# A change to a kernel

A Trainium2 kernel in Tile for eight cores. Each change is traced through the code before it is run; then its result is given, and at the end why.

## The inputs

From the reference program:

~~~python
kernel_name = 'mk_adj_ffn_d1_adj_r2_56a2d4'
~~~

The reference program's inputs, by name, type and shape, before any split over the cores:

~~~text
x: bfloat16 [8, 1024, 128]
adj: bfloat16 [8, 1024, 1024]
nodemask: bfloat16 [8, 1024]
L0_gnn_weight: bfloat16 [5, 128, 128]
L0_gnn_w_ih: bfloat16 [384, 128]
L0_gnn_w_hh: bfloat16 [384, 128]
L0_gnn_b_ih: bfloat16 [384]
L0_gnn_b_hh: bfloat16 [384]
L0_ffn_Wr: bfloat16 [128, 8]
L0_ffn_br: bfloat16 [8]
L0_ffn_W1: bfloat16 [8, 128, 256]
L0_ffn_b1: bfloat16 [8, 256]
L0_ffn_W2: bfloat16 [8, 256, 128]
L0_ffn_b2: bfloat16 [8, 128]
L0_ffn_gamma: bfloat16 [128]
L0_ffn_beta: bfloat16 [128]
~~~

## The kernel

This version passes the check below.

~~~python
import math
from concourse import bass, mybir
from concourse.kernels.custom_comms.operand import get_peer_info
from concourse.libnrt import PhysicalAddress, logical_to_physical_core_id
from concourse.masks import make_identity
ACT = mybir.ActivationFunctionType
ALU = mybir.AluOpType
AX = mybir.AxisListType
ENG = mybir.EngineType
BF = mybir.dt.bfloat16
F32 = mybir.dt.float32
U32 = mybir.dt.uint32
P = 128
N = 1024
NB = 8
NC = 4
CW = 256
E = 8
L = 5
CORES = [list(range(8))]
LN_EPS = 1e-5
EXP_LN_SET = "natural_log_exp_and_others"
ORDER = """
    ag.0A gr.0 r.0 a.31 ag.2V gz.0 z.0 hz.1 ag.1V a.03 gr.1 r.1 gz.1 t.0 zh.0V u.0 hr.2 z.1 t.1 a.23 gr.2
    a.13 zc.0 a.33 u.1 hr.3 nn.0 v.0 hz.2 r.2 zc.1 gz.2 ag.3A nn.1 h.0 z.2 m.0+ t.2 ms.0A+ hz.3 zh.1G v.1
    u.2 gr.3 hr.0+ gz.3 h.1 zh.2G r.3 a.02+ z.3 t.3 m.1+ zc.2 nn.2 ms.1A+ u.3 v.2 a.01+ zc.3 a.00+ nn.3 h.2
    v.3 zh.3G hz.0+ xp+ h.3 xa+ x+ ya+ hr.1+ a.10+ m.2+ ms.2A+ a.12+ a.11+ m.3+ a.20+ a.21+ ms.3A+ a.30+
    a.32+ a.22+
""".split()
FIRST = """
    ag.0A hr.1 cv.3 hr.0 hz.0 gr.0 ag.1A cv.2 gz.0 cv.1 gr.1 f.0 hz.1 r.0 gz.1 t.0 f.1 z.0 f.2 zh.0G f.3
    zc.0 r.1 u.0 t.1 z.1 u.1 zc.1 nn.0 nn.1 zh.1G hr.2 v.0 ag.2A h.0 v.1 h.1 ag.3A hr.3 gr.2 m.0+ hz.3 r.2
    gr.3 hz.2 ms.0V+ t.2 r.3 gz.2 t.3 gz.3 z.2 m.1+ u.2 xp+ z.3 zc.2 a.00+ hr.0+ zh.2G zh.3G ms.1A+ hr.1+
    a.10+ nn.2 a.12+ a.02+ u.3 v.2 nn.3 zc.3 h.2 a.11+ xa+ m.2+ hz.0+ ms.2A+ v.3 a.01+ h.3 x+ m.3+ ya+
    ms.3A+ a.21+ a.20+ a.30+ a.32+ a.22+
""".split()
LAST = """
    ag.0A ag.2V gr.0 a.31 r.0 ag.1V gz.0 z.0 t.0 hz.1 u.0 a.23 gr.1 zc.0 gz.1 a.33 r.1 t.1 zm.0V a.03 zh.0G
    hr.2 z.1 gr.2 nn.0 a.13 zc.1 hz.2 gz.2 r.2 ag.3A hr.3 gr.3 z.2 v.0 zx.0G u.1 t.2 hz.3 zh.1G h.0 zx.1G
    nn.1 gz.3 u.2 zm.1G zc.2 r.3 zh.2V t.3 zm.2G z.3 zc.3 u.3 v.1 zh.3V zx.2G nn.2 zx.3G ce.0 sq.01A sq.00A
    h.1 zm.3V nn.3 v.2 v.3 h.2 tl ce.1 h.3 sq.11V ce.2 sq.21A ce.3 sq.20A sq.10V sq.30V sq.31A
""".split()
def input_shard_spec():
    shard = ("core_a", "core_b", "hbm")
    return {
        "x": (shard, None, None),
        "adj": (shard, None, None),
        "nodemask": (shard, None),
    }
def chip_core(arm, rank):
    logical = arm.logical - arm.logical % 8 + rank
    return PhysicalAddress.from_phys(logical_to_physical_core_id(logical, arm.node_id_4), node_id=arm.node_id_4)
def send(nc, cc, arm, c, every, mine, out_v):
    rank = arm.logical % 8
    if rank:
        to = get_peer_info(arm.pa, chip_core(arm, 0))
        cc.remote_dma(
            every[:, rank, :], mine, remote_sem=cc.sems[c],
            pid=to.peer_pid, routing_id=to.peer_routing_id, dma_engine_mask=to.peer_dma_mask,
        )
        return
    cc.wait_entry_barrier(synchronizes=[every[:]])
    nc.sync.dma_start(out_v[c][:, 0], mine)
    inc = sum(bin(get_peer_info(chip_core(arm, r), arm.pa).peer_dma_mask).count("1") for r in range(1, 8))
    cc.wait_inc(cc.sems[c], inc, acquire=[every[:]])
    nc.sync.dma_start(out_v[c][:, 1:], every[:, 1:])
def kernel(tc, ins, outs):
    nc = tc.nc
    out = outs[0]
    mm = nc.tensor.matmul
    V = nc.vector
    S = nc.scalar
    G = nc.gpsimd
    with (
        tc.sbuf_pool(name="const", bufs=1) as const,
        tc.sbuf_pool(name="work", bufs=2) as work,
        tc.psum_pool(name="psum", bufs=1) as psum,
    ):
        def ps(tag, shape, dt=F32):
            return psum.tile(shape, dt, name="ps" + tag, tag=tag, bufs=2)
        S.preload_act_table_set(EXP_LN_SET)
        load = nc.sync.dma_start
        xs = [const.tile([P, 2, 2, P], BF, name=f"xs{u}") for u in range(2)]
        for u in range(2):
            load(xs[u][:], ins["x"][0].rearrange("(c p b) d -> p c b d", c=NC, b=2)[:, 2 * u : 2 * u + 2])
        pieces = [(b, b + 2, j, j + 1) for j in range(2) for b in range(0, NB, 2)]
        adj = [const.tile([P, hi - lo, (jh - jl) * 512], BF, name=f"adj{lo}{jl}") for lo, hi, jl, jh in pieces]
        amat = [const.tile([P, hi - lo, (jh - jl) * 512], BF, name=f"amat{lo}{jl}") for lo, hi, jl, jh in pieces]
        half = {
            (b, j): amat[i][:, b - lo, (j - jl) * 512 : (j - jl + 1) * 512]
            for i, (lo, hi, jl, jh) in enumerate(pieces) for b in range(lo, hi) for j in range(jl, jh)
        }
        adj_src = ins["adj"][0].rearrange("(b p) j -> p b j", p=P)
        def load_adj(i):
            lo, hi, jl, jh = pieces[i]
            load(adj[i][:], adj_src[:, lo:hi, jl * 512 : jh * 512])
        wg = [const.tile([P, P], BF, name=f"wg{l}") for l in range(L)]
        wih = const.tile([P, 3, P], BF, name="wih")
        whh = const.tile([P, 3, P], BF, name="whh")
        bias_rows = const.tile([6, P], BF, name="bias_rows")
        load(wg[0][:], ins["L0_gnn_weight"][0])
        load_adj(0)
        load(whh[:], ins["L0_gnn_w_hh"].rearrange("(p g) d -> p g d", g=3))
        load_adj(1)
        load(wih[:], ins["L0_gnn_w_ih"].rearrange("(p g) d -> p g d", g=3))
        load_adj(2)
        load_adj(3)
        load(bias_rows[0:3, :], ins["L0_gnn_b_ih"].rearrange("(g c) -> g c", c=P))
        load(bias_rows[3:6, :], ins["L0_gnn_b_hh"].rearrange("(g c) -> g c", c=P))
        for i in range(4, 8):
            load_adj(i)
        for l in range(1, L):
            load(wg[l][:], ins["L0_gnn_weight"][l])
        rows = const.tile([1, 2 * P + E], BF, name="rows")
        load(rows[:, 0:P], ins["L0_ffn_gamma"][:].unsqueeze(0))
        load(rows[:, P : 2 * P], ins["L0_ffn_beta"][:].unsqueeze(0))
        load(rows[:, 2 * P :], ins["L0_ffn_br"][:].unsqueeze(0))
        wr = const.tile([P, E], BF, name="wr")
        load(wr[:], ins["L0_ffn_Wr"][:, :])
        b1r = const.tile([E, 2, P], BF, name="b1r")
        load(b1r[:], ins["L0_ffn_b1"].rearrange("e (g f) -> e g f", f=P))
        b2r = const.tile([E, P], BF, name="b2r")
        load(b2r[:], ins["L0_ffn_b2"][:, :])
        maskT = const.tile([P, N], BF, name="maskT")
        load(maskT[:], ins["nodemask"][:, :].broadcast_to([P, N]))
        w1 = const.tile([P, E, 2 * P], BF, name="w1")
        load(w1[:], ins["L0_ffn_W1"].rearrange("e d f -> d e f"))
        w2 = const.tile([P, E, 2, P], BF, name="w2")
        load(w2[:], ins["L0_ffn_W2"].rearrange("e (g f) d -> f e g d", f=P))
        warm_src = const.tile([P, 512], BF, name="warm_src")
        V.memset(warm_src[:], 0.0)
        ident = const.tile([P, P], BF, name="ident")
        make_identity(nc, ident[:])
        cr = const.tile([P, P + E], BF, name="cr")
        eps = const.tile([P, 1], F32, name="eps")
        V.memset(eps[:], LN_EPS)
        ones_row = const.tile([1, P], BF, name="ones_row")
        V.memset(ones_row[:], 1.0)
        ones = const.tile([P, P], BF, name="ones")
        G.memset(ones[:], 1.0)
        neghalf = const.tile([P, 4], F32, name="neghalf")
        G.memset(neghalf[:], -0.5)
        iota = const.tile([E, 1], F32, name="iota")
        G.iota(iota[:], pattern=[[0, 1]], base=0, channel_multiplier=1, allow_small_or_imprecise_dtypes=True)
        xT = const.tile([P, NC, CW], BF, name="xT")
        hT = [work.tile([P, CW], BF, name=f"hT{c}") for c in range(NC)]
        wihT = const.tile([P, 3, P], BF, name="wihT")
        whhT = const.tile([P, 3, P], BF, name="whhT")
        bias = const.tile([P, 6], F32, name="bias")
        brz = const.tile([P, 2], F32, name="brz")
        b1T = const.tile([P, 2, E], F32, name="b1T")
        gb = const.tile([P, 2 * P], BF, name="gb")
        def warm(n, tag="M"):
            pw = ps(tag, [P, 512])
            for i in range(n):
                mm(pw[:], lhsT=warm_src[:, 0:P], rhs=warm_src[:], start=True, stop=True)
        late = []
        def late_weights():
            pc = ps("M", [P, 2 * E + E + 2 * P])
            for g in range(2):
                mm(pc[:, g * E : (g + 1) * E], lhsT=b1r[:, g, :], rhs=ident[0:E, 0:E], start=True, stop=True)
            mm(pc[:, 2 * E : 3 * E], lhsT=cr[:, 0:P], rhs=wr[:], start=True, stop=True)
            mm(pc[:, 3 * E :], lhsT=ones_row[:], rhs=rows[:, 0 : 2 * P], start=True, stop=True)
            late.append(pc)
        def late_weights_out():
            (pc,) = late
            S.copy(gb[:], pc[:, 3 * E :])
            S.copy(b1T[:].rearrange("p g e -> p (g e)"), pc[:, 0 : 2 * E])
            S.mul(cr[:, P:], pc[:, 2 * E : 3 * E], 1.0 / N)
        x1T = [const.tile([P, CW], BF, name=f"x1T{c}") for c in range(NC)]
        hm = [None] * NC
        mcols = [maskT[:, c * CW : (c + 1) * CW] for c in range(NC)]
        def message(l, c, h):
            pm = ps("M", [P, 2, P])
            for k in range(2):
                mm(pm[:, k, :], lhsT=h[:, k * P : (k + 1) * P], rhs=wg[l][:], start=True, stop=True)
            return pm
        def copy(engine, dst, src):
            if engine == "V":
                V.tensor_copy(dst, src)
            else:
                S.copy(dst, src)
        def message_out(engine, c, pm):
            ms = work.tile([P, 2, P], BF, name=f"ms{c}")
            copy(engine, ms[:], pm[:])
            return ms
        class Aggregate:
            def __init__(self):
                self.bank = [None, None]
                self.left = [16, 16]
            def add(self, q, c, ms, width=1, ks=(0, 1)):
                j = q // 2
                lo = q % 2 * CW
                if self.bank[j] is None:
                    self.bank[j] = ps("A", [P, 512])
                for k in ks:
                    self.left[j] -= width
                    mm(
                        self.bank[j][:, lo : lo + width * CW], lhsT=ms[:, k, :],
                        rhs=half[2 * c + k, j][:, lo : lo + width * CW],
                        start=(self.left[j] == 16 - width), stop=(self.left[j] == 0), skip_group_check=True,
                    )
            def out(self, engine, q):
                a = work.tile([P, CW], BF, name=f"ag{q}")
                copy(engine, a[:], self.bank[q // 2][:, q % 2 * CW : (q % 2 + 1) * CW])
                return a
        def gate_h(bank, g0, g1, h):
            mm(bank[:, 0, :], lhsT=whhT[:, g0, :], rhs=h[:], start=True, stop=False, skip_group_check=True)
            if g1 is not None:
                mm(bank[:, 1, :], lhsT=whhT[:, g1, :], rhs=h[:], start=False, stop=False, skip_group_check=True)
        def gate_i(bank, i, g, ag, stop):
            mm(bank[:, i, :], lhsT=wihT[:, g, :], rhs=ag[:], start=False, stop=stop, skip_group_check=True)
        def sig(name, src, g):
            r = work.tile([P, CW], BF, name=name)
            S.activation(r[:], src, ACT.Sigmoid, bias=brz[:, g : g + 1])
            return r
        def product(engine, name, a, b):
            o = work.tile([P, CW], BF, name=name)
            (V if engine == "V" else G).tensor_tensor(o[:], a, b, op=ALU.mult)
            return o
        def reset_term(c, prn, r):
            t = work.tile([P, CW], BF, name=f"t{c}")
            V.scalar_tensor_tensor(t[:], prn[:, 1, :], bias[:, 5:6], r[:], op0=ALU.add, op1=ALU.mult)
            return t
        def candidate(c, pzi, t):
            t2 = work.tile([P, CW], BF, name=f"t2{c}")
            V.tensor_tensor(t2[:], pzi[:, 1, :], t[:], op=ALU.add)
            return t2
        def tanh(c, t2):
            nn = work.tile([P, CW], BF, name=f"nn{c}")
            S.activation(nn[:], t2[:], ACT.Tanh, bias=bias[:, 2:3])
            return nn
        def complement(c, z):
            zc = work.tile([P, CW], BF, name=f"zc{c}")
            V.tensor_scalar(zc[:], z[:], -1.0, 1.0, op0=ALU.mult, op1=ALU.add)
            return zc
        w2c = const.tile([P, E, 2, P], BF, name="w2c")
        b2c = const.tile([E, P], BF, name="b2c")
        groups = [(0, 3), (3, 6), (6, 8)]
        means = []
        def experts_mean(l):
            lo, hi = groups[l]
            nm = const.tile([P, 2 * (hi - lo)], F32, name=f"nm{l}")
            V.tensor_reduce(nm[:], w2[:, lo:hi].rearrange("f e g d -> f (e g) d"), axis=AX.X, op=ALU.add)
            V.tensor_scalar(nm[:], nm[:], 1.0 / P, None, op0=ALU.mult)
            means.append(nm)
        def experts_centre(l):
            lo, hi = groups[l]
            G.tensor_tensor(
                w2c[:, lo:hi].rearrange("f e g d -> f (e g) d"),
                w2[:, lo:hi].rearrange("f e g d -> f (e g) d"),
                means[l][:].unsqueeze(2).broadcast_to([P, 2 * (hi - lo), P]), op=ALU.subtract,
            )
        def b2_centre():
            nb = work.tile([E, 1], F32, name="nb")
            V.tensor_reduce(nb[:], b2r[:], axis=AX.X, op=ALU.add)
            V.tensor_scalar(nb[:], nb[:], -1.0 / P, None, op0=ALU.mult)
            V.tensor_scalar(b2c[:], b2r[:], nb[:], None, op0=ALU.add)
        xcn = [const.tile([P, 2, P], BF, name=f"xcn{c}") for c in range(NC)]
        lgt = const.tile([P, NC, 2, E], F32, name="lgt")
        mvx = const.tile([P, NC, 2, 2], F32, name="mvx")
        rstd = const.tile([P, NC, 2], F32, name="rstd")
        x1v = [t[:].rearrange("d (p b) -> d b p", b=2) for t in x1T]
        pxn = [None] * NC
        def ln2_center(c):
            pxn[c] = ps("M" if c < 2 else "A", [P, 2, P + E])
            for b in range(2):
                mm(pxn[c][:, b, :], lhsT=x1v[c][:, b, :], rhs=cr[:], start=True, stop=True)
        pending = []
        def ln2_square(c, blocks, on_dve):
            for b in blocks:
                if on_dve:
                    st = const.tile([P, 6], F32, name=f"stx{c}{b}")
                    V.bn_stats(st[:], pxn[c][:, b, 0:P])
                    pending.append((mvx[:, c, b, :], st))
                else:
                    junk = work.tile([P, P], BF, name="junk")
                    S.activation(
                        junk[:], pxn[c][:, b, 0:P], ACT.Square, scale=P**-0.5, accum_out=mvx[:, c, b, 1:2]
                    )
        def ln2_logit(c):
            V.tensor_copy(lgt[:, c], pxn[c][:, :, P:])
        def ln2_out(c):
            S.copy(xcn[c][:], pxn[c][:, :, 0:P])
        ordered = tc.manual_schedule(engines={ENG.PE, ENG.Activation, ENG.DVE, ENG.Pool})
        ordered.__enter__()
        def convert(i):
            V.tensor_scalar(amat[i][:], adj[i][:], 0.0, None, op0=ALU.not_equal)
        def token_slots(t):
            return t.rearrange("d (p b) -> d b p", b=2)
        def transposed(src, tag):
            px = ps(tag, [P, 2, CW])
            for i in range(2):
                for b in range(2):
                    mm(token_slots(px[:, i, :])[:, b, :], lhsT=src[:, i, b, :], rhs=ident[:], start=True, stop=True)
            return px
        def gate_weights(src):
            pt = ps("RZ", [P, 3 * P])
            for g in range(3):
                mm(
                    pt[:].rearrange("d (p g) -> d g p", g=3)[:, g, :], lhsT=src[:, g, :], rhs=ident[:],
                    start=True, stop=True,
                )
            return pt
        stx = [const.tile([P, 2, 2, 6], F32, name=f"st0{u}") for u in range(2)]
        mv0 = [const.tile([P, 2, 2, 2], F32, name=f"mv0{u}") for u in range(2)]
        rs0 = [const.tile([P, 2, 2], F32, name=f"rs0{u}") for u in range(2)]
        dg0 = [const.tile([P, 2, 2, P], BF, name=f"dg0{u}") for u in range(2)]
        nm0 = [const.tile([P, 2, 2, 2], BF, name=f"nmean0{u}") for u in range(2)]
        blocks = [(i, b) for i in range(2) for b in range(2)]
        def x_stats(u):
            for i, b in blocks:
                V.bn_stats(stx[u][:, i, b, :], xs[u][:, i, b, :])
        def x_aggr(u):
            for i, b in blocks:
                V.bn_aggr(mv0[u][:, i, b, :], stx[u][:, i, b, :])
            ln0 = work.tile([P, 2, 2], F32, name="ln0")
            S.activation(ln0[:], mv0[u][:, :, :, 1], ACT.Ln, bias=eps[:])
            S.activation(rs0[u][:], ln0[:], ACT.Exp, scale=-0.5)
        def x_scale(u):
            for i, b in blocks:
                V.tensor_scalar(dg0[u][:, i, b, :], ident[:], rs0[u][:, i, b : b + 1], None, op0=ALU.mult)
        def x_mean(u):
            mean = mv0[u][:, :, :, 0]
            V.tensor_scalar(nm0[u][:, 0], mean, -1.0, None, op0=ALU.mult)
            V.scalar_tensor_tensor(nm0[u][:, 1], mean, -1.0, nm0[u][:, 0], op0=ALU.mult, op1=ALU.subtract)
        def x_normal(u):
            px = ps("IH", [P, 2, CW])
            for i, b in blocks:
                terms = [nm0[u][:, k, i, b : b + 1].broadcast_to([P, P]) for k in range(2)] + [xs[u][:, i, b, :]]
                for n, term in enumerate(terms):
                    mm(
                        token_slots(px[:, i, :])[:, b, :], lhsT=term, rhs=dg0[u][:, i, b, :],
                        start=(n == 0), stop=(n == 2), skip_group_check=True,
                    )
            return px
        warm(10)
        h = {0: hT}
        ms = {0: [None] * NC}
        aggs = {0: Aggregate()}
        bank_rn = {}
        bank_zi = {}
        def gates_h(l, c):
            bank_rn[l, c] = ps("RZ", [P, 2, CW])
            gate_h(bank_rn[l, c], 0, 2, h[l][c])
        def gates_hz(l, c):
            bank_zi[l, c] = ps("IH", [P, 2, CW])
            gate_h(bank_zi[l, c], 1, None, h[l][c])
        def first_aggregate(j, c, ks=(0, 1)):
            aggs[0].add(2 * j, c, ms[0][c], 2, ks)
        x_stats(0)
        x_aggr(0)
        x_mean(0)
        x_stats(1)
        x_aggr(1)
        x_scale(0)
        x_mean(1)
        convert(0)
        x_scale(1)
        px = x_normal(0)
        for i in range(2):
            S.copy(hT[i][:], px[:, i, :])
        pt = [gate_weights(whh)]
        for c in range(2):
            ms[0][c] = message_out("A", c, message(0, c, hT[c]))
        px = x_normal(1)
        pt.append(gate_weights(wih))
        V.tensor_copy(hT[2][:], px[:, 0, :])
        S.copy(hT[3][:], px[:, 1, :])
        first_aggregate(0, 0)
        S.copy(whhT[:].rearrange("d g c -> d (g c)"), pt[0][:])
        convert(1)
        for c in range(2, 4):
            ms[0][c] = message_out("A", c, message(0, c, hT[c]))
        first_aggregate(0, 1)
        pb = ps("M", [P, 6])
        mm(pb[:], lhsT=bias_rows[:], rhs=ident[0:6, 0:6], start=True, stop=True)
        S.preload_act_table(ACT.Sigmoid)
        for c in range(2, 4):
            convert(c)
            first_aggregate(0, c)
        V.tensor_copy(bias[:], pb[:])
        V.tensor_tensor(brz[:], bias[:, 0:2], bias[:, 3:5], op=ALU.add)
        V.tensor_copy(wihT[:].rearrange("d g c -> d (g c)"), pt[1][:])
        convert(4)
        V.tensor_scalar(cr[:, 0:P], ident[:], -1.0 / P, None, op0=ALU.add)
        def masked(c):
            hm[c] = product("G", f"hm{c}", h[L - 1][c][:], mcols[c])
        def step(l, kind, c, q, engine):
            last = l == L - 1
            if kind == "tl":
                S.preload_act_table_set(EXP_LN_SET)
            elif kind == "ce":
                ln2_center(c)
            elif kind == "sq":
                ln2_square(c, (q,), engine == "V")
            elif kind == "m":
                value["m", l, c] = message(l, c, h[l][c])
            elif kind == "ms":
                ms.setdefault(l, [None] * NC)[c] = message_out(engine, c, value["m", l, c])
            elif kind == "a":
                aggs.setdefault(l, Aggregate()).add(q, c, ms[l][c])
            elif kind == "f":
                first_aggregate(1, c)
            elif kind == "cv":
                convert(4 + c)
            elif kind == "hr":
                gates_h(l, c)
            elif kind == "hz":
                gates_hz(l, c)
            elif kind == "ag":
                value["ag", c] = aggs[l].out(engine, c)
            elif kind == "gr":
                gate_i(bank_rn[l, c], 0, 0, value["ag", c], True)
            elif kind == "gz":
                gate_i(bank_zi[l, c], 0, 1, value["ag", c], False)
                gate_i(bank_zi[l, c], 1, 2, value["ag", c], True)
            elif kind == "r":
                value["r", c] = sig(f"r{c}", bank_rn[l, c][:, 0, :], 0)
            elif kind == "z":
                value["z", c] = sig(f"z{c}", bank_zi[l, c][:, 0, :], 1)
            elif kind == "zh":
                value["zh", c] = product(engine, f"zh{c}", value["z", c][:], (hm if last else h[l])[c][:])
                if l == L - 2 and c == 3:
                    masked(0)
                    masked(1)
            elif kind == "zx":
                zx = work.tile([P, CW], BF, name=f"zx{c}")
                (V if engine == "V" else G).tensor_tensor(zx[:], value["zh", c][:], xT[:, c, :], op=ALU.add)
                value["zh", c] = zx
            elif kind == "zm":
                value["zc", c] = product(engine, f"zcm{c}", value["zc", c][:], mcols[c])
            elif kind == "t":
                value["t", c] = reset_term(c, bank_rn[l, c], value["r", c])
            elif kind == "u":
                value["u", c] = candidate(c, bank_zi[l, c], value["t", c])
            elif kind == "nn":
                value["nn", c] = tanh(c, value["u", c])
            elif kind == "zc":
                value["zc", c] = complement(c, value["z", c])
            elif kind == "v":
                value["v", c] = product("V", f"v{c}", value["zc", c][:], value["nn", c][:])
            elif kind == "h":
                dst = x1T[c] if last else work.tile([P, CW], BF, name=f"hT{c}")
                V.tensor_tensor(dst[:], value["v", c][:], value["zh", c][:], op=ALU.add)
                h.setdefault(l + 1, [None] * NC)[c] = dst
                if l == L - 2 and c == 3:
                    masked(2)
                    masked(3)
            elif kind == "x":
                if last:
                    b2_centre()
                else:
                    experts_mean(l - 1)
            elif kind == "ya":
                if not last:
                    experts_centre(l - 1)
            elif kind == "xp":
                if l == 1:
                    late_weights()
                elif l < 4:
                    value["xp"] = transposed(xs[l - 2], "M")
            elif kind == "xa":
                if l == 1:
                    late_weights_out()
                elif l < 4:
                    S.copy(xT[:, 2 * l - 4 : 2 * l - 2, :], value["xp"][:])
        value = {}
        queue = []
        def parse(word):
            kind, _, place = word.rstrip("+-").partition(".")
            engine = place[-1] if place[-1:] in ("A", "V", "G") else None
            c, q = ([int(d) for d in place.rstrip("AVG")] + [0, 0])[:2]
            return kind, c, q, engine
        for word in FIRST:
            step(word.count("+"), *parse(word))
        for i, word in enumerate(ORDER):
            ahead = word.count("+") - word.count("-")
            kind, c, q, engine = parse(word)
            for l in range(1, L):
                at = (l - ahead, i)
                if (1, 0) <= at < (L - 1, 0):
                    queue.append((at, l, kind, c, q, engine))
        queue.sort(key=lambda item: item[0])
        for _, *item in queue:
            step(*item)
        for word in LAST:
            step(L - 1, *parse(word))
        for dst, st in pending:
            V.bn_aggr(dst, st[:])
        x1b = [const.tile([P, 4, P], BF, name=f"x1b{q}") for q in range(2)]
        px1 = []
        for q in range(2):
            px = ps("IH", [P, 4, P], BF)
            for i in range(2):
                for b in range(2):
                    nc.tensor.transpose(px[:, 2 * i + b, :], x1v[2 * q + i][:, b, :], ident[:])
            px1.append(px)
        def x1_natural(q):
            V.tensor_tensor(x1b[q][:], px1[q][:], gb[:, P:].unsqueeze(1).broadcast_to([P, 4, P]), op=ALU.add)
        lnv = work.tile([P, NC * 2], F32, name="lnv")
        S.activation(lnv[:], mvx[:, :, :, 1].rearrange("p c b -> p (c b)"), ACT.Ln, bias=eps[:])
        S.activation(rstd[:].rearrange("p c b -> p (c b)"), lnv[:], ACT.Exp, scale=-0.5)
        for c in range(NC):
            ln2_logit(c)
        x1_natural(0)
        prod = work.tile([P, NC * 2, E], BF, name="prod")
        V.tensor_tensor(
            prod[:], lgt[:].rearrange("p c b e -> p (c b) e"),
            rstd[:].rearrange("p c b -> p (c b)").unsqueeze(2).broadcast_to([P, NC * 2, E]), op=ALU.mult,
        )
        warm(2, "RZ")
        pl = ps("RZ", [P, E])
        mm(pl[:], lhsT=ones_row[:], rhs=rows[:, 2 * P :], start=True, stop=False)
        for i in range(2 * NC):
            mm(pl[:], lhsT=ones[:], rhs=prod[:, i, :], start=False, stop=(i == 2 * NC - 1))
        dg = [const.tile([P, 2, P], BF, name=f"dg{c}") for c in range(NC)]
        xn2T = [const.tile([P, 2, CW], BF, name=f"xn2T{q}") for q in range(2)]
        def diagonal(c):
            eng = G if c == 3 else V
            for b in range(2):
                eng.tensor_scalar(dg[c][:, b, :], ident[:], rstd[:, c, b : b + 1], None, op0=ALU.mult)
        def normal(q):
            pn = ps("RZ", [P, 2, CW])
            for i in range(2):
                for b in range(2):
                    c = 2 * q + i
                    mm(
                        pn[:, i, b * P : (b + 1) * P], lhsT=xcn[c][:, b, :], rhs=dg[c][:, b, :],
                        start=True, stop=True,
                    )
            S.copy(xn2T[q][:], pn[:])
        for c in range(NC):
            ln2_out(c)
        diagonal(3)
        x1_natural(1)
        diagonal(0)
        nmx = work.tile([P, 1], F32, name="nmx")
        V.tensor_reduce(nmx[:], pl[:], axis=AX.X, op=ALU.max, negate=True)
        ex = work.tile([P, E], F32, name="ex")
        sm = work.tile([P, 1], F32, name="sm")
        S.activation(ex[:], pl[:], ACT.Exp, bias=nmx[:], accum_out=sm[:])
        S.preload_act_table(ACT.Gelu)
        ri = work.tile([P, 1], F32, name="ri")
        V.reciprocal(ri[:], sm[:])
        rw = work.tile([P, E], F32, name="rw")
        V.tensor_scalar(rw[:], ex[:], ri[:], None, op0=ALU.mult)
        rwall = work.tile([P, 8, E], F32, name="rwall")
        with tc.collective(replica_groups=CORES, shared_outs=[rwall[:]], sems=1) as cc:
            inc = cc.remote_dma_broadcast_einops(rwall[:], rw[:], remote_sem=cc.sems[0], repeat="R p f -> S p R f")
            cc.wait_inc(cc.sems[0], inc, acquire=[rwall[:]])
        cap = float(math.ceil(8 * N * 1.25 / E)) / N
        rwc = work.tile([P, E], F32, name="rwc")
        diagonal(1)
        V.tensor_scalar(rwc[:], rw[:], cap, None, op0=ALU.mult)
        diagonal(2)
        warm(4)
        normal(0)
        normal(1)
        warm(2)
        every = [const.tile([P, 8, CW], BF, name=f"every{c}") for c in range(NC)]
        sends = tc.collective(replica_groups=CORES, shared_outs=[t[:] for t in every], sems=NC)
        cs = sends.__enter__()
        tot = work.tile([P, E], F32, name="tot")
        V.tensor_reduce(tot[:], rwall[:].rearrange("p r e -> p e r"), axis=AX.X, op=ALU.add)
        sc = work.tile([P, E], F32, name="sc")
        V.reciprocal(sc[:], tot[:])
        ss = work.tile([P, E], F32, name="ss")
        V.scalar_tensor_tensor(ss[:], sc[:], 1.0 / cap, rwc[:], op0=ALU.min, op1=ALU.mult)
        top = work.tile([P, 8], F32, name="top")
        V.max(top[:], ss[:])
        idx = work.tile([P, 8], U32, name="idx")
        V.max_index(idx[:], top[:], ss[:])
        sh = work.tile([P, E], F32, name="sh")
        V.tensor_scalar(sh[:], top[:], top[:, 0:1], None, op0=ALU.subtract)
        th = work.tile([P, E], F32, name="th")
        S.activation(th[:], sh[:], ACT.Tanh, scale=0.5)
        def expert(engine, k):
            return nc.values_load(
                idx[0:1, k : k + 1], engines=[engine], min_val=0, max_val=E - 1,
                skip_runtime_bounds_check_because="max_index of a row of 8 values is within 0..7",
            )
        e_pe = [expert(ENG.PE, 0), None]
        e_ac = [expert(ENG.Activation, k) for k in range(2)]
        e_dv = [expert(ENG.DVE, 0), None]
        dn = work.tile([P, E], F32, name="dn")
        V.tensor_scalar(dn[:], th[:], -1.0, 1.0, op0=ALU.mult, op1=ALU.add)
        idf = work.tile([E, 2], F32, name="idf")
        V.tensor_copy(idf[:], idx[0:E, 0:2])
        V.reciprocal(dn[:], dn[:])
        hot = work.tile([E, 2], F32, name="hot")
        V.tensor_tensor(hot[:], idf[:], iota[:].broadcast_to([E, 2]), op=ALU.is_equal)
        ex2 = work.tile([P, E], F32, name="ex2")
        sm2 = work.tile([P, 1], F32, name="sm2")
        V.scalar_tensor_tensor(ex2[:], th[:], 1.0, dn[:], op0=ALU.add, op1=ALU.mult, accum_out=sm2[:])
        ri2 = work.tile([P, 1], F32, name="ri2")
        V.reciprocal(ri2[:], sm2[:])
        df = work.tile([P, 1], F32, name="df")
        V.tensor_scalar(df[:], ex2[:, 0:1], ex2[:, 1:2], ri2[:], op0=ALU.subtract, op1=ALU.mult)
        e_dv[1] = expert(ENG.DVE, 1)
        mix = work.tile([E, 2], F32, name="mix")
        V.tensor_scalar(mix[:, 0:1], hot[:, 0:1], hot[:, 1:2], 0.5, op0=ALU.subtract, op1=ALU.mult)
        V.tensor_scalar(mix[:, 1:2], hot[:, 0:1], hot[:, 1:2], 0.5, op0=ALU.add, op1=ALU.mult)
        hid = [const.tile([P, 4, 512], BF, name=f"hid{q}") for q in range(2)]
        pf = [[], []]
        def first(q, n):
            k, f = n // 2, n % 2
            if e_pe[k] is None:
                e_pe[k] = expert(ENG.PE, k)
            p1 = ps((("RZ", "IH"), ("A", "M"))[q][f] if (q, n) != (1, 3) else "RZ", [P, 512])
            mm(
                p1[:],
                lhsT=w1[:, bass.ds(e_pe[k], 1), f * P : (f + 1) * P].rearrange("p o f -> p (o f)"),
                rhs=xn2T[q][:].rearrange("p i q -> p (i q)"), start=True, stop=True,
            )
            pf[q].append(p1)
        for n in range(4):
            first(0, n)
        for n in range(3):
            first(1, n)
        def gelu(c, n):
            q, lo = c // 2, (c % 2) * CW
            k, f = n // 2, n % 2
            S.activation(
                hid[q][:, n, lo : lo + CW], pf[q][n][:, lo : lo + CW], ACT.Gelu,
                bias=b1T[:, f, bass.ds(e_ac[k], 1)],
            )
        t2w = work.tile([P, 1], F32, name="t2w")
        for n in range(2):
            gelu(0, n)
        S.activation(t2w[:], df[:], ACT.Tanh, scale=0.5)
        for n in range(2, 4):
            gelu(0, n)
        for n in range(4):
            gelu(1, n)
        tw = work.tile([P, 2], F32, name="tw")
        V.tensor_scalar(tw[:, 0:1], t2w[:], 0.5, 0.5, op0=ALU.mult, op1=ALU.add)
        V.tensor_scalar(tw[:, 1:2], t2w[:], -0.5, 0.5, op0=ALU.mult, op1=ALU.add)
        wcol = work.tile([E, 1], BF, name="wcol")
        V.tensor_scalar(wcol[:], mix[:, 0:1], t2w[0:E, :], mix[:, 1:2], op0=ALU.mult, op1=ALU.add)
        w2s = []
        for k in range(2):
            wk = work.tile([P, 2, P], BF, name=f"w2s{k}")
            V.tensor_scalar(
                wk[:].unsqueeze(1), w2c[:, bass.ds(e_dv[k], 1), :, :], tw[:, k : k + 1], None, op0=ALU.mult
            )
            w2s.append(wk)
        py = [None] * NC
        def second(c):
            q, lo = c // 2, (c % 2) * CW
            py[c] = ps(("M", "IH", "RZ", "IH")[c], [P, 2, P])
            for b in range(2):
                mm(
                    py[c][:, b, :], lhsT=dg[c][:, b, :], rhs=xcn[c][:, b, :],
                    start=(b == 0), stop=False, skip_group_check=True,
                )
            for b in range(2):
                mm(
                    py[c][:, b, :], lhsT=wcol[:].broadcast_to([E, P]), rhs=b2c[:],
                    start=False, stop=False, skip_group_check=True,
                )
            for n in range(4):
                for b in range(2):
                    mm(
                        py[c][:, b, :], lhsT=hid[q][:, n, lo + b * P : lo + (b + 1) * P],
                        rhs=w2s[n // 2][:, n % 2, :], start=False, stop=(n == 3), skip_group_check=True,
                    )
        out_v = out.rearrange("r (c p b) d -> c p r (b d)", c=NC, b=2)
        r3 = [None] * NC
        def ln3(c, o):
            if o is not None:
                yn = work.tile([P, 2, P], BF, name="yn")
                for b in range(2):
                    V.scalar_tensor_tensor(
                        yn[:, b, :], py[o][:, b, :], r3[o][:, b : b + 1], gb[:, 0:P], op0=ALU.mult, op1=ALU.mult
                    )
            if c is not None:
                st = work.tile([P, 2, 6], F32, name="st")
                mv = work.tile([P, 2, 2], F32, name="mv")
                V.bn_stats(st[:, 0, :], py[c][:, 0, :])
            if o is not None:
                fin = work.tile([P, 2, P], BF, name=f"fin{o}")
                V.tensor_tensor(fin[:], yn[:], x1b[o // 2][:, o % 2 * 2 : o % 2 * 2 + 2, :], op=ALU.add)
            if c is not None:
                V.bn_stats(st[:, 1, :], py[c][:, 1, :])
                for b in range(2):
                    V.bn_aggr(mv[:, b, :], st[:, b, :])
                r3[c] = work.tile([P, 2], F32, name="r3")
                ve = work.tile([P, 2], F32, name="ve")
                V.tensor_scalar(ve[:], mv[:, :, 1], LN_EPS, None, op0=ALU.add)
            if o is not None:
                flat = fin[:].rearrange("p b d -> p (b d)")
                for arm in tc.SwitchCoreId([ENG.Pool, ENG.SP]):
                    send(nc, cs, arm, o, every[o], flat, out_v)
            if c is not None:
                G.tensor_tensor(r3[c][:], ve[:], neghalf[:, 0:2], op=ALU.pow)
        second(0)
        ln3(0, None)
        first(1, 3)
        for n in range(4):
            gelu(2, n)
        second(1)
        ln3(1, None)
        for n in range(4):
            gelu(3, n)
        second(2)
        ln3(2, 0)
        second(3)
        ln3(3, 1)
        ln3(None, 2)
        ln3(None, 3)
        sends.__exit__(None, None, None)
        ordered.__exit__(None, None, None)
~~~

## The check

Each version is built for the chip and then run in the instruction-level simulator with its race detector on. The run must end, and the outputs must be finite and agree with the reference within bounds. A version can fail by a data race, a semaphore race, a deadlock, NaN or inf, wrong values, a read of memory that it has not written, or a refusal by the build. The simulator fills memory that was never written with NaN and refuses most reads of bytes that still belong to an earlier tile. Tile gives a tile its slot at its first write; tiles of one tag take their slots in the order in which the code first writes them, while other ready work may be reordered; a deadlock over slots is found when the kernel is built.

## Change 1, to the kernel above

~~~diff
--- before.py
+++ after.py
@@ -304,33 +304,40 @@
             return pt
         stx = [const.tile([P, 2, 2, 6], F32, name=f"st0{u}") for u in range(2)]
         mv0 = [const.tile([P, 2, 2, 2], F32, name=f"mv0{u}") for u in range(2)]
-        rs0 = [const.tile([P, 2, 2], F32, name=f"rs0{u}") for u in range(2)]
+        rs0 = [const.tile([P, 2, 2], BF, name=f"rs0{u}") for u in range(2)]
         dg0 = [const.tile([P, 2, 2, P], BF, name=f"dg0{u}") for u in range(2)]
         nm0 = [const.tile([P, 2, 2, 2], BF, name=f"nmean0{u}") for u in range(2)]
         blocks = [(i, b) for i in range(2) for b in range(2)]
-        def x_stats(u):
+        def x_stats(u, blocks=blocks):
             for i, b in blocks:
                 V.bn_stats(stx[u][:, i, b, :], xs[u][:, i, b, :])
         def x_aggr(u):
             for i, b in blocks:
                 V.bn_aggr(mv0[u][:, i, b, :], stx[u][:, i, b, :])
+        def x_rstd(u, between=lambda: None):
             ln0 = work.tile([P, 2, 2], F32, name="ln0")
             S.activation(ln0[:], mv0[u][:, :, :, 1], ACT.Ln, bias=eps[:])
+            between()
             S.activation(rs0[u][:], ln0[:], ACT.Exp, scale=-0.5)
         def x_scale(u):
-            for i, b in blocks:
-                V.tensor_scalar(dg0[u][:, i, b, :], ident[:], rs0[u][:, i, b : b + 1], None, op0=ALU.mult)
-        def x_mean(u):
+            V.tensor_tensor(
+                dg0[u][:].rearrange("p i b q -> p (i b) q"), ident[:].unsqueeze(1).broadcast_to([P, 4, P]),
+                rs0[u][:].rearrange("p i b -> p (i b)").unsqueeze(2).broadcast_to([P, 4, P]), op=ALU.mult,
+            )
+        def x_mean(u, k):
             mean = mv0[u][:, :, :, 0]
-            V.tensor_scalar(nm0[u][:, 0], mean, -1.0, None, op0=ALU.mult)
-            V.scalar_tensor_tensor(nm0[u][:, 1], mean, -1.0, nm0[u][:, 0], op0=ALU.mult, op1=ALU.subtract)
-        def x_normal(u):
-            px = ps("IH", [P, 2, CW])
-            for i, b in blocks:
+            if k == 0:
+                V.tensor_scalar(nm0[u][:, 0], mean, -1.0, None, op0=ALU.mult)
+            else:
+                V.scalar_tensor_tensor(nm0[u][:, 1], mean, -1.0, nm0[u][:, 0], op0=ALU.mult, op1=ALU.subtract)
+        def x_normal(c, tag):
+            u, i = c // 2, c % 2
+            px = ps(tag, [P, CW])
+            for b in range(2):
                 terms = [nm0[u][:, k, i, b : b + 1].broadcast_to([P, P]) for k in range(2)] + [xs[u][:, i, b, :]]
                 for n, term in enumerate(terms):
                     mm(
-                        token_slots(px[:, i, :])[:, b, :], lhsT=term, rhs=dg0[u][:, i, b, :],
+                        token_slots(px[:])[:, b, :], lhsT=term, rhs=dg0[u][:, i, b, :],
                         start=(n == 0), stop=(n == 2), skip_group_check=True,
                     )
             return px
@@ -350,29 +357,35 @@
             aggs[0].add(2 * j, c, ms[0][c], 2, ks)
         x_stats(0)
         x_aggr(0)
-        x_mean(0)
-        x_stats(1)
+        x_rstd(0)
+        x_stats(1, blocks[:1])
+        x_mean(0, 0)
+        x_stats(1, blocks[1:2])
+        x_mean(0, 1)
+        x_stats(1, blocks[2:3])
+        x_scale(0)
+        x_stats(1, blocks[3:])
         x_aggr(1)
-        x_scale(0)
-        x_mean(1)
+        x_mean(1, 0)
         convert(0)
+        x_mean(1, 1)
         x_scale(1)
-        px = x_normal(0)
-        for i in range(2):
-            S.copy(hT[i][:], px[:, i, :])
+        px = [x_normal(c, "IH") for c in range(2)]
+        x_rstd(1, lambda: S.copy(hT[0][:], px[0][:]))
+        S.copy(hT[1][:], px[1][:])
         pt = [gate_weights(whh)]
         for c in range(2):
             ms[0][c] = message_out("A", c, message(0, c, hT[c]))
-        px = x_normal(1)
+        px += [x_normal(2, "A"), x_normal(3, "IH")]
+        first_aggregate(0, 0)
         pt.append(gate_weights(wih))
-        V.tensor_copy(hT[2][:], px[:, 0, :])
-        S.copy(hT[3][:], px[:, 1, :])
-        first_aggregate(0, 0)
+        V.tensor_copy(hT[2][:], px[2][:])
+        S.copy(hT[3][:], px[3][:])
+        first_aggregate(0, 1)
         S.copy(whhT[:].rearrange("d g c -> d (g c)"), pt[0][:])
         convert(1)
         for c in range(2, 4):
             ms[0][c] = message_out("A", c, message(0, c, hT[c]))
-        first_aggregate(0, 1)
         pb = ps("M", [P, 6])
         mm(pb[:], lhsT=bias_rows[:], rhs=ident[0:6, 0:6], start=True, stop=True)
         S.preload_act_table(ACT.Sigmoid)
~~~

### Trace

1. The diff in order.
   - `rs0` becomes BF (two const tiles, [P,2,2]).
   - `x_stats` gains a `blocks` argument.
   - `x_aggr` loses its two activations. They become `x_rstd(u, between)`, using work tag `ln0`, with a callback between Ln and Exp.
   - `x_scale` becomes one `V.tensor_tensor` per `u` over [P,4,P].
   - `x_mean` is split by `k`.
   - `x_normal` works per chunk `c`, on a [P,CW] PSUM tile with a chosen tag.
   - The prologue is reordered: the statistics interleave; `x_rstd(1, ...)` comes after the first two `x_normal` calls; PSUM tags are IH, IH, A, IH; `first_aggregate(0, 0)` and `first_aggregate(0, 1)` move up.

2. `rs0` in BF. The old code multiplied the identity by an fp32 rstd and rounded into BF `dg0`. The new code rounds rstd to BF in the Exp write and then multiplies by 1 or 0. The Vector engine computes in fp32 internally, so the diagonal carries the same rounded value. Off-diagonal products are 0 for any finite rstd. `rs0` has no reader other than `x_scale`. Precision is unchanged.

3. The operands of the new `x_scale`. Output `dg0[u]` viewed as `p (i b) q` is [P,4,P]. `ident[:].unsqueeze(1).broadcast_to([P, 4, P])` has step 0 on the middle dimension, and the rstd view has step 0 on the last. All three sit in SBUF from partition 0, so the two inputs start in the same quadrant, which avoids the hang that the Trainium skill describes for Vector inputs in different quadrants. The index (i,b) pairs correctly on both sides. The form is legal.

4. Statistics. `x_stats(1, blocks[:1])`, `[1:2]`, `[2:3]` and `[3:]` write the four blocks (0,0), (0,1), (1,0), (1,1) of `stx[1]`, all before `x_aggr(1)`. `x_aggr(0)` precedes `x_rstd(0)`. `x_mean(0, 0)` writes `nm0[0][:, 0]` before `x_mean(0, 1)` reads it; for u=1, `x_mean(1, 0)` likewise precedes `x_mean(1, 1)`. Every value here has its writer ahead of its reader.

5. Who writes `rs0` before `x_scale` reads it? For u=0: `x_rstd(0)` is called directly after `x_aggr(0)`, and `x_scale(0)` follows the third `x_stats(1, ...)`. The write comes first.

6. For u=1 the new sequence reads: `x_aggr(1)`, `x_mean(1, 0)`, `convert(0)`, `x_mean(1, 1)`, `x_scale(1)`, `px = [x_normal(c, "IH") for c in range(2)]`, `x_rstd(1, lambda: ...)`. The only line that writes `rs0[1]` is `S.activation(rs0[u][:], ln0[:], ACT.Exp, scale=-0.5)`, now inside `x_rstd`. Is there an earlier call with u=1? The old one was inside `x_aggr(1)`, and the diff takes those lines out of it; the only other `x_rstd` call is `x_rstd(0)`. So `x_scale(1)` is traced with no earlier write of `rs0[1]`.

7. Could the dependency tracker still place the Exp first? Tile derives read-after-write edges from access history as instructions are traced. At `x_scale(1)` the history of `rs0[1]` is empty, so no such edge exists; the later Exp gets a write-after-read edge and must follow the read. `tc.manual_schedule` names Activation and DVE as engines whose order is set by the code. Nothing turns the pair around. `rs01` is a const tile of its own name, with no previous user that could supply values; Tile would give it a slot only at the later Exp. The Vector read meets bytes that nobody has written. This holds on every schedule.

8. PSUM tags. `x_normal(0)` and `x_normal(1)` take both IH slots. `x_normal(3, "IH")` reuses the slot of `px[0]`, freed by `S.copy(hT[0][:], px[0][:])`, which is issued in the callback between Ln and Exp. That copy reads only PE work for u=0, whose moving operand comes from `x_scale(0)`. Tag A: `px[2]` takes the first slot, `aggs[0].bank[0]` the second. `bank[1]` at `f.0` needs `px[2]` freed, by `V.tensor_copy(hT[2][:], px[2][:])`, issued well before. The RZ tag has `whh` and then `wih`; `hr.1` in `FIRST` waits for the `whhT` copy, which is earlier. No slot cycle appears.

9. Flags in `x_normal`. A [P,CW] fp32 tile is 1 KiB, so it lies in one bank. For b=0, three matmuls run with start on n=0 and stop on n=2; then b=1 starts with n=0 and clears the bank's bits. The Trainium skill's PSUM page says such a clear touches bits, not data. Group b=0 is finished by then, and token slots for b=0 and b=1 are disjoint columns. The sums survive.

10. The moved `first_aggregate`. `first_aggregate(0, 0)` calls `add(0, 0, ms[0][0], 2, ks)` and reads `half[0, 0]` and `half[1, 0]`. `pieces` starts (0,2,0,1), (2,4,0,1), so both lie in `amat[0]`, written by `convert(0)` earlier. That closes.

11. `first_aggregate(0, 1)` reads `half[2, 0]` and `half[3, 0]`, which lie in `amat[1]`. Its writer is `convert(1)`. In the old code `convert(1)` stood before this call. In the new code the order is `S.copy(hT[3][:], px[3][:])`, `first_aggregate(0, 1)`, `S.copy(whhT...)`, `convert(1)`. No other call converts piece 1: the later ones are `convert(c)` for c=2,3, `convert(4)`, and the `cv` words with 4+c for c=1,2,3. So the matmuls read `amat[1]` as their moving operand before its first write. The messages `ms[0][1]` are written by then, so only the adjacency operand is missing. This is a second fault of the same kind.

12. The remaining `first_aggregate` calls for c=2 and c=3 each follow their `convert(c)`. The `left` countdown from 16 still goes 14, 12, 10, ... with c=0 first, so start and stop land as before.

13. Weighing. Two reads precede the only write of their tile: `x_scale(1)` on `rs0[1]`, and `first_aggregate(0, 1)` on `amat[1]`. The first comes earlier in the code, and `x_normal(2)` and `x_normal(3)` consume its result. Both are certain on every schedule. If execution continued, NaN would follow, but the read itself is met first. The expected failure is a read of unwritten memory, at `x_scale(1)`; a complaint about the tile lacking a slot would be the same fault seen at build time.

Verdict before the run: it reads memory that it has not written, or goes out of bounds (chance of passing: 3 in 100).

### Result

The version read memory that it had not written, or went out of bounds.

~~~text
concourse.bass_interp.WorkerFailure: Worker process crashed during simulation: 1 (exit code 1), 2 (exit code 1), 3 (exit code 1), 4 (exit code 1), 5 (exit code 1), 6 (exit code 1), 7 (exit code 1), 8 (exit code 1)
Worker 1 raised RuntimeError: Attempt to read data for sbuf tensor rs01_214 (id: 76) accessed memory that's uninitialized
(The other workers' errors are in this exception's `raised`, and on stderr.)
~~~

## Trying a fix

Step 6 found it: `rs01_214` is `rs0[1]`, read by `x_scale(1)` ahead of `x_rstd(1, ...)`, and all eight workers stop there. Step 11's `amat[1]` is the same slip. Each read must follow its writer; moving `x_scale(1)` down keeps the callback after `px[0]` exists.

~~~diff
--- before.py
+++ after.py
@@ -370,7 +370,7 @@
         convert(0)
         x_mean(1, 1)
-        x_scale(1)
         px = [x_normal(c, "IH") for c in range(2)]
         x_rstd(1, lambda: S.copy(hT[0][:], px[0][:]))
+        x_scale(1)
         S.copy(hT[1][:], px[1][:])
         pt = [gate_weights(whh)]
@@ -382,7 +382,7 @@
         V.tensor_copy(hT[2][:], px[2][:])
         S.copy(hT[3][:], px[3][:])
+        convert(1)
         first_aggregate(0, 1)
         S.copy(whhT[:].rearrange("d g c -> d (g c)"), pt[0][:])
-        convert(1)
         for c in range(2, 4):
             ms[0][c] = message_out("A", c, message(0, c, hT[c]))
~~~

The Exp now writes `rs0[1]` before the Vector engine reads it, and `convert(1)` fills `amat[1]` before the matmuls read it. `x_normal(0)` and `x_normal(1)` need only `x_scale(0)`, so the wait of `x_scale(1)` closes no cycle. The order within the Vector queue around `convert(1)` is unchanged. The IH and A slots are all released by earlier-issued copies. What remains is a small risk of a fault that the first read hid. Chance of passing: 93 in 100.

The patched version passed the check.

The pass confirms both moves together, on the simulator and not on a chip; neither hunk was tested alone. The patch cures both reads and keeps the split and interleaving. By the code, restoring `first_aggregate(0, 1)` to its old place would also serve for the second read (not run). "all eight workers stop there" overreads: eight exited, but only worker 1's tile is printed. "need only `x_scale(0)`" is false: those calls also read `nm0[0]` and `xs[0]`.

## Why change 1 failed

Tile builds read-after-write edges from the access history, so a write traced after a read can only be ordered behind it. The same rule covers the second fault, the matmuls that read `amat[1]`. Before the change the Exp stood inside `x_aggr(1)`, ahead of `x_scale(1)`, and `convert(1)` stood ahead of `first_aggregate(0, 1)`.

A chip would be harmed too: by the code, `dg0[1]` would be scaled by whatever bytes SBUF held, and half the nodes, chunks 2 and 3, would be normalised with them (not run).

The trace in hindsight. The forecast was right, and steps 6 and 7 decided it.

The build-time complaint that step 13 held possible did not come: the build finished, and the simulator refused the read as uninitialized. The message does not show when Tile gave `rs0[1]` its slot, so step 7's clause about the slot is left open.

Step 11's second fault is not named by the message. It rests on the code: the patched version passed with `convert(1)` moved up, but no run had the first fault mended and the second left in.

To carry over. When a helper is split and its calls are reordered under Tile, list for every tile the calls that write it and check that each is traced before the readers of what it writes, for each loop index separately: here u=0 was in order and u=1 was not.
